# A change to a kernel

A Trainium2 kernel in Tile for eight cores. Each change is traced through the code before it is run; then its result is given, and at the end why.

## The inputs

From the reference program:

~~~python
kernel_name = 'mk_conv_preact_d2_conv_nhwc128_6dbc7b'
~~~

The reference program's inputs, by name, type and shape, before any split over the cores:

~~~text
x: bfloat16 [1, 256, 256, 128]
L0_conv_mask: bfloat16 [1, 256, 256]
L0_conv_gamma: bfloat16 [128]
L0_conv_beta: bfloat16 [128]
L0_conv_Wq: bfloat16 [128, 256]
L0_conv_Wk: bfloat16 [128, 256]
L0_conv_Wv: bfloat16 [128, 256]
L0_conv_Wb: bfloat16 [128, 4]
L0_conv_Wu: bfloat16 [128, 256]
L0_conv_bu: bfloat16 [256]
L0_conv_Wo: bfloat16 [256, 128]
L0_conv_bo: bfloat16 [128]
L1_conv_w_in: bfloat16 [512, 128]
L1_conv_conv_w: bfloat16 [256, 1, 3, 3]
L1_conv_conv_b: bfloat16 [256]
L1_conv_x_proj_w: bfloat16 [4, 40, 256]
L1_conv_dt_w: bfloat16 [4, 256, 8]
L1_conv_dt_b: bfloat16 [4, 256]
L1_conv_A_logs: bfloat16 [1024, 16]
L1_conv_Ds: bfloat16 [1024]
L1_conv_ln_w: bfloat16 [256]
L1_conv_ln_b: bfloat16 [256]
L1_conv_w_out: bfloat16 [128, 256]
~~~

## The kernel

This version passes the check below. Parts that the changes do not touch are left out, as marked.

~~~python
import numpy as np
import concourse.bass as bass
from concourse import mybir
from concourse.kernels.custom_comms import mesh
bf = mybir.dt.bfloat16
f32 = mybir.dt.float32
i32 = mybir.dt.int32
OP = mybir.AluOpType
AF = mybir.ActivationFunctionType
AX = mybir.AxisListType
GROUPS = [list(range(8))]
PSUM = bass.MemoryType.PSUM
DRAM = bass.MemoryType.DRAM
def input_shard_spec():
    k8 = ("core_a", "core_b", "hbm")
    k4 = ("core_a", "core_b")
    return {
        "x": (None, k8, None, None),
        "L1_conv_x_proj_w": (k4, None, None),
        "L1_conv_dt_w": (k4, "hbm", None),
        "L1_conv_dt_b": (k4, "hbm"),
        "L1_conv_A_logs": (k8, None),
        "L1_conv_Ds": (k8,),
    }
def tile_plan():
# ... lines 26 to 31 left out
    tiles = [[] for _ in range(8)]
    for n, (a, b, turned) in enumerate(quads):
        t0 = (a, 15 - b) if turned else (a, b)
        A, B = t0
# ... lines 36 to 38 left out
    return tiles
def seen_as(j, k):
    if j < 28:
        gray = (0, 1, 3, 2)
        return (j // 4) * 4 + gray[gray[j % 4] ^ k]
    if j < 30:
        return 28 + ((j - 28) ^ (k >> 1))
    return 30 + ((j - 30) ^ ((k & 1) ^ (k >> 1)))
def kernel(tc, ins, outs):
# ... lines 48 to 52 left out
    tiles = tile_plan()
# ... lines 54 to 68 left out
        for j, (A, B) in enumerate(tiles[r]):
            own_np[r, 3 * j : 3 * j + 3] = [16 * (B % 8), 16 * A, B // 8]
    own_d = nc.inline_tensor(own_np, name="own_table")
    xg = nc.dram_tensor("xg", [128, 256, 2, 128], bf)
    pb_all = nc.dram_tensor("pb_all", [8, 4, 8192], bf)
    ys = nc.dram_tensor("ys", [128, 8, 8192], bf)
    yr = nc.dram_tensor("yr", [128, 8, 8192], bf)
    xod = nc.dram_tensor("xod", [128, 4, 2048], bf)
    dg = [nc.dram_tensor(f"dg{i}", [4, 32 * 8208], bf) for i in range(2)]
    x_in = ins["x"]
    W = {n[3:] if n.startswith("L0_") else n[8:]: a for n, a in ins.items() if n != "x"}
    V, S, P, T = nc.vector, nc.scalar, nc.gpsimd, nc.tensor
    with tc.tile_pool(name="const", bufs=1) as cp, tc.tile_pool(name="l1c", bufs=1) as kp:
        identf = cp.tile([128, 128], f32, name="identf")
        nc.sync.dma_start(identf[:], eye_d[:, :])
        ident = cp.tile([128, 128], bf, name="ident")
        V.tensor_copy(ident[:], identf[:])
        grp = cp.tile([128, 128], f32, name="grp")
        nc.sync.dma_start(grp[:], grp_d[:, :])
        mhalf = cp.tile([128, 64], f32, name="mhalf")
        V.memset(mhalf[:], -0.5)
        ones = cp.tile([128, 128], bf, name="ones")
        V.memset(ones[:], 1.0)
        onesf = cp.tile([128, 128], f32, name="onesf")
        V.memset(onesf[:], 1.0)
        ones256 = cp.tile([128, 128], bf, name="ones256")
        V.memset(ones256[:], 1.0 / 256.0)
        epsc = cp.tile([128, 1], f32, name="epsc")
        V.memset(epsc[:], 1e-5)
        r2 = cp.tile([128, 1], f32, name="r2")
        b2 = cp.tile([128, 1], f32, name="b2")
        def group_norm_affine(pool, psum, blocks, rt, bt, eps, tag):
            gram = psum.tile([128, 512], f32, name="gram", tag="gram")
            n = len(blocks)
            for i, blk in enumerate(blocks):
                T.matmul(gram[:, 0:128], blk, blk, start=(i == 0), stop=(i == n - 1))
            gsum = psum.tile([128, 512], f32, name="gsum", tag="gsum")
            for i, blk in enumerate(blocks):
                T.matmul(gsum[:, 0:1], blk, ones[:, 0:1], start=(i == 0), stop=(i == n - 1))
            st = pool.tile([128, 2], f32, name="st" + tag)
            dg = pool.tile([128, 128], f32, name="dg" + tag)
            V.tensor_copy(st[:, 0:1], gsum[:, 0:1])
            V.tensor_tensor(dg[:], gram[:, 0:128], identf[:], OP.mult)
            V.reduce_sum(st[:, 1:2], dg[:], axis=AX.X)
            sg = pool.tile([128, 8, 2], f32, name="sg" + tag)
            mesh.tile_mesh_allgather_device(tc, sg[:], st[:], "R p f -> S p R f", replica_groups=GROUPS)
            tot = pool.tile([128, 2], f32, name="tot" + tag)
            V.reduce_sum(tot[:], sg[:].rearrange("p r f -> p f r"), axis=AX.X)
            mps = psum.tile([128, 512], f32, name="mps", tag="gsum")
            T.matmul(mps[:, 0:2], grp[:], tot[:], start=True, stop=True)
            mv = pool.tile([128, 2], f32, name="mv" + tag)
            V.tensor_copy(mv[:], mps[:, 0:2])
            sq = pool.tile([128, 1], f32, name="sq" + tag)
            V.tensor_tensor(sq[:], mv[:, 0:1], mv[:, 0:1], OP.mult)
            va = pool.tile([128, 1], f32, name="va" + tag)
            V.tensor_tensor(va[:], mv[:, 1:2], sq[:], OP.subtract)
            vb = pool.tile([128, 1], f32, name="vb" + tag)
            V.tensor_scalar(vb[:], va[:], 0.0, eps, OP.max, OP.add)
            P.tensor_tensor(rt[:], vb[:], mhalf[:, 0:1], OP.pow)
            V.scalar_tensor_tensor(bt[:], mv[:, 0:1], -1.0, rt[:], OP.mult, OP.mult)
        sel = kp.tile([128, 4, 128], bf, name="sel")
        wc = kp.tile([128, 9, 256], bf, name="wc")
        wx = kp.tile([128, 2, 96], bf, name="wx")
        dtw = kp.tile([8, 128], bf, name="dtw")
        sv = kp.tile([128, 8], f32, name="sv")
        negA = kp.tile([128, 16], f32, name="negA")
        dsd = kp.tile([128, 128], bf, name="dsd")
        wz = kp.tile([128, 256], bf, name="wz")
        wout = kp.tile([128, 2, 128], bf, name="wout")
        lnw = kp.tile([128, 4], f32, name="lnw")
        with tc.tile_pool(name="l0", bufs=1) as lp, tc.tile_pool(name="l0w", bufs=2) as wp:
            xt = lp.tile([128, 64, 128], bf, name="xt")
# ... lines 141 to 145 left out
            wq = lp.tile([128, 256], bf, name="wq")
            wk = lp.tile([128, 256], bf, name="wk")
            wv = lp.tile([128, 256], bf, name="wv")
            wu = lp.tile([128, 256], bf, name="wu")
            wb = lp.tile([128, 4], bf, name="wb")
            wo = lp.tile([128, 2, 128], bf, name="wo")
# ... lines 152 to 155 left out
            bo = lp.tile([1, 128], bf, name="bo")
            nc.scalar.dma_start(bo[:], W["conv_bo"].rearrange("(o c) -> o c", o=1))
            small = lp.tile([128, 4], bf, name="small")
# ... lines 159 to 161 left out
            smallf = lp.tile([128, 4], f32, name="smallf")
            V.tensor_copy(smallf[:], small[:])
            hbu = lp.tile([128, 2], f32, name="hbu")
            V.tensor_scalar(hbu[:], smallf[:, 2:4], 0.5, None, OP.mult)
            mfull = lp.tile([128, 2, 256], bf, name="mfull")
            nc.scalar.dma_start(mfull[:], W["conv_mask"][0].rearrange("(b p) v -> p b v", p=128))
            mown = lp.tile([32, 256], bf, name="mown")
# ... lines 169 to 171 left out
            r1 = lp.tile([128, 1], f32, name="r1")
            b1 = lp.tile([128, 1], f32, name="b1")
            xnT = lp.tile([128, 8192], bf, name="xnT")
            bias = lp.tile([128, 2, 4, 256], bf, name="bias")
            mT = lp.tile([128, 32, 2], f32, name="mT")
            x2 = lp.tile([128, 64, 128], bf, name="x2")
            with tc.tile_pool(name="l0pa", bufs=1, space=PSUM) as pa:
                group_norm_affine(lp, pa, [xt[:, i, :] for i in range(64)], r1, b1, 1e-5, "a")
                rb = lp.tile([128, 128], bf, name="rb")
                bb = lp.tile([128, 128], bf, name="bb")
                for src, dst in ((r1, rb), (b1, bb)):
                    rw = wp.tile([128, 128], f32, name="rw")
                    V.tensor_scalar(rw[:], onesf[:], src[:], None, OP.mult)
                    rp = pa.tile([128, 512], f32, name="rp", tag="gsum")
                    T.matmul(rp[:, 0:128], rw[:], identf[:], start=True, stop=True)
                    V.tensor_copy(dst[:], rp[:, 0:128])
                for b in range(2):
                    mp = pa.tile([128, 512], f32, name="mp", tag="gram")
                    T.matmul(mp[:, 0:32], mown[:, 128 * b : 128 * b + 128], ident[0:32, 0:32], start=True, stop=True)
                    V.tensor_copy(mT[:, :, b], mp[:, 0:32])
                st6 = lp.tile([128, 64, 6], f32, name="st6")
                mv = lp.tile([128, 64, 2], f32, name="mv")
                for q in range(8):
                    sl = slice(8 * q, 8 * q + 8)
                    x1 = wp.tile([128, 8, 128], bf, name="x1")
# ... lines 197 to 201 left out
                rs = lp.tile([128, 64], f32, name="rs")
                S.activation(rs[:], mv[:, :, 1], AF.Abs_reciprocal_sqrt, bias=epsc[:])
                nm = lp.tile([128, 64], f32, name="nm")
                V.scalar_tensor_tensor(nm[:], mv[:, :, 0], -1.0, rs[:], OP.mult, OP.mult)
                for q in range(16):
                    xn = wp.tile([128, 4, 128], bf, name="xn", bufs=3)
# ... lines 208 to 215 left out
                    tp = pa.tile([128, 512], bf, name="tp", tag="tp", bufs=2)
# ... lines 217 to 221 left out
                pbT = lp.tile([4, 8192], bf, name="pbT")
                for q in range(16):
                    pp = pa.tile([4, 512], f32, name="pp", tag="pp", bufs=2)
# ... lines 225 to 229 left out
                with (
                    tc.tile_pool(name="pre", bufs=1) as qp,
                    tc.tile_pool(name="prep", bufs=1, space=PSUM) as pq,
                ):
                    self32 = qp.tile([128, 512], f32, name="self32")
                    nc.sync.dma_start(self32[:], sel_d[bass.ds(kdir, 1), :, :].rearrange("o p f -> (o p) f"))
                    V.tensor_copy(sel[:].rearrange("p a b -> p (a b)"), self32[:])
                    wi = qp.tile([128, 2, 128], bf, name="wi")
                    cwt = qp.tile([128, 2, 9], bf, name="cwt")
                    cbt = qp.tile([128, 2], bf, name="cbt")
                    xpw = qp.tile([40, 2, 128], bf, name="xpw")
# ... lines 241 to 249 left out
                    cwv = qp.tile([128, 4, 18], f32, name="cwv")
# ... lines 251 to 259 left out
                    cws = qp.tile([128, 18], f32, name="cws")
                    nc.sync.dma_start(cws[:], cwv[:, bass.ds(kdir, 1), :].rearrange("p o t -> p (o t)"))
                    V.tensor_copy(sv[:, 0:2], cbt[:])
                    for hf in range(2):
                        for t in range(9):
                            ws = qp.tile([128, 128], bf, name="ws", bufs=2)
                            V.tensor_scalar(ws[:], wi[:, hf, :], cws[:, 9 * hf + t : 9 * hf + t + 1], None, OP.mult)
                            wps = pq.tile([128, 128], bf, name="wps", bufs=2)
# ... lines 268 to 270 left out
                    for hf in range(2):
                        xps = pq.tile([128, 128], bf, name="wps", bufs=2)
                        T.transpose(xps[:, 0:40], xpw[:, hf, :], ident[0:40, 0:40])
                        V.tensor_copy(wx[:, hf, 0:8], xps[:, 0:8])
                        V.tensor_copy(wx[:, hf, 48:64], xps[:, 8:24])
                        V.tensor_copy(wx[:, hf, 32:48], xps[:, 24:40])
                    dtl = qp.tile([128, 8], bf, name="dtl")
                    nc.sync.dma_start(dtl[:], W["dt_w"][0])
                    dps = pq.tile([128, 128], bf, name="wps", bufs=2)
                    T.transpose(dps[0:8, :], dtl[:], ident[:])
                    V.tensor_copy(dtw[:], dps[0:8, :])
                    sb_ = qp.tile([128, 8], bf, name="sb_")
# ... lines 283 to 289 left out
                    al = qp.tile([128, 16], bf, name="al")
                    nc.sync.dma_start(al[:], W["A_logs"][:, :])
                    ea = qp.tile([128, 16], f32, name="ea")
                    S.activation(ea[:], al[:], AF.Exp)
                    V.tensor_scalar(negA[:], ea[:], -1.0, None, OP.mult)
                    wzl = qp.tile([128, 2, 128], bf, name="wzl")
                    nc.sync.dma_start(wzl[:], W["w_in"][256:512, :].rearrange("(h d) c -> d h c", d=128))
                    wol = qp.tile([128, 256], bf, name="wol")
                    nc.sync.dma_start(wol[:], W["w_out"][:, :])
                    for hf in range(2):
                        zps = pq.tile([128, 128], bf, name="wps", bufs=2)
                        T.transpose(zps[:], wzl[:, hf, :], ident[:])
                        V.tensor_copy(wz[:, 128 * hf : 128 * hf + 128], zps[:])
                        ops_ = pq.tile([128, 128], bf, name="wps", bufs=2)
                        T.transpose(ops_[:], wol[:, 128 * hf : 128 * hf + 128], ident[:])
                        V.tensor_copy(wout[:, hf, :], ops_[:])
                pbs = lp.tile([128, 2, 4, 256], bf, name="pbs")
# ... lines 307 to 311 left out
                mb = lp.tile([128, 2, 256], f32, name="mb")
# ... lines 313 to 319 left out
            with (
                tc.tile_pool(name="l0pb", bufs=1, space=PSUM) as pb,
                tc.tile_pool(name="l0q", bufs=4) as rq,
                tc.tile_pool(name="l0r", bufs=3) as rp_,
            ):
                rows, units = {}, {}
                def project(row, kinds):
                    r = rows.setdefault(row, {})
                    xr = xnT[:, 256 * row : 256 * row + 256]
                    for kind, w in kinds:
                        pr = pb.tile([128, 2, 256], f32, name="pr", tag="pr", bufs=2)
                        for b in range(2):
                            if kind == "v":
                                T.matmul(pr[:, b, :], xr[:, 128 * b : 128 * b + 128], w[:], start=True, stop=True)
                            else:
                                T.matmul(pr[:, b, :], w[:, 128 * b : 128 * b + 128], xr, start=True, stop=True)
                        r["p" + kind] = pr
                def settle(row, kinds):
                    r = rows[row]
                    for kind in kinds:
                        pr = r.pop("p" + kind)
                        dst = rq.tile([128, 2, 256], bf, name=kind + "T")
# ... lines 342 to 351 left out
                def attend(m):
                    qb, r = m % 2, rows[m // 2]
                    sc = pb.tile([128, 4, 256], f32, name="sc", tag="sc", bufs=2)
# ... lines 355 to 366 left out
                def exps(m):
                    un = units[m]
                    un["ngm"] = rp_.tile([128, 4], f32, name="ngm")
                    V.tensor_reduce(un["ngm"][:], un["sc"][:], axis=AX.X, op=OP.max, negate=True)
                    un["E"] = rp_.tile([128, 4, 256], bf, name="E")
                    un["sm"] = rp_.tile([128, 4], f32, name="sm")
                    for h in range(4):
                        S.activation(
                            un["E"][:, h, :], un["sc"][:, h, :], AF.Exp, bias=un["ngm"][:, h : h + 1],
                            accum_out=un["sm"][:, h : h + 1],
                        )
                def normalise(m):
                    un = units[m]
                    ri = rp_.tile([128, 4], f32, name="ri")
                    V.reciprocal(ri[:], un["sm"][:])
                    un["En"] = rp_.tile([128, 4, 256], bf, name="En")
                    P.tensor_tensor(un["En"][:], un["E"][:], ri[:].unsqueeze(2).to_broadcast([128, 4, 256]), OP.mult)
                def turn(m):
                    un = units[m]
                    un["et"] = pb.tile([128, 8, 128], bf, name="et", tag="et", bufs=1)
                    for h in range(4):
                        for b in range(2):
                            T.transpose(un["et"][:, 2 * h + b, :], un["En"][:, h, 128 * b : 128 * b + 128], ident[:])
                def turned(m):
                    un = units[m]
                    un["ets"] = rp_.tile([128, 8, 128], bf, name="ets")
                    if m % 2 == 0:
                        V.tensor_copy(un["ets"][:], un["et"][:])
                    else:
                        S.copy(un["ets"][:], un["et"][:])
                def values(m):
                    un, r, qb = units[m], rows[m // 2], m % 2
                    ov = pb.tile([128, 2, 128], f32, name="ov", tag="of", bufs=1)
                    for h in range(4):
                        for b in range(2):
                            T.matmul(
                                ov[64 * (h % 2) : 64 * (h % 2) + 64, h // 2, :],
                                r["v"][:, b, 64 * h : 64 * h + 64], un["ets"][:, 2 * (2 * (h % 2) + h // 2) + b, :],
                                start=(b == 0), stop=(b == 1),
                            )
                    un["og"] = rp_.tile([128, 2, 128], bf, name="og")
                    V.scalar_tensor_tensor(
                        un["og"][:], r["u"][:, :, 128 * qb : 128 * qb + 128], 1.0, ov[:], OP.add, OP.mult
                    )
                def combine(m):
                    og = units.pop(m)["og"]
                    fo = pb.tile([128, 128], f32, name="fo", tag="of", bufs=1)
# ... lines 414 to 426 left out
                ET = mybir.EngineType
                with tc.manual_schedule(engines={ET.DVE, ET.Pool, ET.Activation, ET.PE}):
# ... lines 429 to 433 left out
                    for t in range(-1, 64 + 4):
                        if t == 4:
                            zer = rq.tile([128, 8208], bf, name="zer", bufs=1)
# ... lines 437 to 462 left out
            with tc.tile_pool(name="l0pc", bufs=1, space=PSUM) as pc:
                group_norm_affine(lp, pc, [x2[:, i, :] for i in range(64)], r2, b2, 1e-5, "b")
        def exchange(g):
            sl = slice(2048 * g, 2048 * g + 2048)
            mesh.tile_mesh_alltoall_device(tc, yr[:, :, sl], ys[:, :, sl], replica_groups=GROUPS)
        scan_phase(tc, nc, dict(
            xg=xg, ys=ys, sel=sel, wc=wc, wx=wx, dtw=dtw, sv=sv, negA=negA, dsd=dsd,
            ident=ident, r2=r2, b2=b2, rev=rev, where=where, dg=dg, own_d=own_d, pid=pid, xod=xod,
            ready=[max(t[0] for tl in tiles for t in tl[8 * g : 8 * g + 8]) for g in range(4)], exchange=exchange,
        ))
        final_phase(tc, nc, dict(
            xod=xod, yr=yr, ident=ident, ones256=ones256, wz=wz, wout=wout, lnw=lnw, r2=r2, b2=b2,
            epsc=epsc, tiles=tiles, out=outs[0],
        ))
def scan_phase(tc, nc, e):
    V, S, P, T = nc.vector, nc.scalar, nc.gpsimd, nc.tensor
    dg = e["dg"]
    xg, ys, sel, wc, wx, dtw, sv = e["xg"], e["ys"], e["sel"], e["wc"], e["wx"], e["dtw"], e["sv"]
    negA, dsd, ident = e["negA"], e["dsd"], e["ident"]
    r2, b2, rev, where = e["r2"], e["b2"], e["rev"], e["where"]
    NCH = 32
    NU = NCH * 32
    ET = mybir.EngineType
    with (
        tc.tile_pool(name="fix", bufs=1) as fx,
        tc.tile_pool(name="ld", bufs=1) as ld,
        tc.tile_pool(name="xcvp", bufs=3) as xp,
        tc.tile_pool(name="chk", bufs=2) as ck,
        tc.tile_pool(name="tmp", bufs=1) as tm,
        tc.tile_pool(name="eap", bufs=6) as ep,
        tc.tile_pool(name="cgp", bufs=5) as gp,
        tc.tile_pool(name="rows", bufs=2, space=DRAM) as dr,
        tc.tile_pool(name="pu", bufs=2, space=PSUM) as pu,
        tc.tile_pool(name="py", bufs=1, space=PSUM) as py,
        tc.tile_pool(name="pc", bufs=1, space=PSUM) as pc,
        tc.tile_pool(name="pp", bufs=1, space=PSUM) as pp,
    ):
        pads = [fx.tile([128, 10, 258], bf, name=f"pad{i}") for i in range(2)]
        for p_ in pads:
            P.memset(p_[:], 0.0)
        hs = [[fx.tile([128, 1028], bf, name=f"h{i}_{j}") for j in range(6)] for i in range(2)]
# ... lines 504 to 508 left out
        units = {}
        def at(step, fn, first=False):
            todo.setdefault(step, ([], []))[0 if first else 1].append(fn)
        tab = fx.tile([1, 96], i32, name="tab")
        nc.sync.dma_start(tab[:], e["own_d"][bass.ds(e["pid"], 1), :])
        def own_tile(j):
            p0 = nc.sync.value_load(tab[0:1, 3 * j : 3 * j + 1], min_val=0, max_val=112)
            s0 = nc.sync.value_load(tab[0:1, 3 * j + 1 : 3 * j + 2], min_val=0, max_val=240)
            b0 = nc.sync.value_load(tab[0:1, 3 * j + 2 : 3 * j + 3], min_val=0, max_val=1)
            jj = j % 8
            nc.sync.dma_start(
                e["xod"][16 * jj : 16 * jj + 16, j // 8].rearrange("h (w c) -> h w c", w=16),
                xg[bass.ds(p0, 16), bass.ds(s0, 16), bass.ds(b0, 1), :].rearrange("w h o c -> h w (o c)"),
            )
        for j in range(32):
            at(100 + 16 * j, lambda j=j: own_tile(j))
        def load_lines(g):
            xr = ld.tile([128, 8, 2, 128], bf, name="xr")
            xc = ld.tile([128, 8, 2, 128], bf, name="xc")
            nc.sync.dma_start(xr[:], xg[:, bass.ds(rev * (248 - 16 * g) + 8 * g, 8), :, :])
            f0, r0 = 8 * g, 248 - 8 * g
            p0 = rev * (r0 % 128 - f0 % 128) + f0 % 128
            bk = rev * (r0 // 128 - f0 // 128) + f0 // 128
            nc.sync.dma_start(
                xc[:], xg[bass.ds(p0, 8), :, bass.ds(bk, 1), :].rearrange("w (hb h) o c -> h w hb (o c)", hb=2)
            )
            lines[g] = (xr, xc)
        def light(step, pe, act):
            hold = {}
            def first():
                hold["t"] = pe()
            at(step, first)
            at(step + 1, lambda: act(hold["t"]), first=True)
        def orient(g, q):
            def pe():
                xr, xc = lines[g]
                if q % 2 and 32 * g - 81 + 2 * q < -8:
                    tp = pc.tile([128, 512], f32, name="cps")[:, :].rearrange("p (a b t) -> p a b t", a=2, b=2)
                else:
                    tp = pp.tile([128, 2, 2, 128], f32, name="tp", tag="pp")[:, :, :, :]
                for jj in range(2):
                    for b in range(2):
                        j = 2 * q + jj
                        o = tp[:, jj, b, :]
                        T.matmul(o, xr[:, j, b, :], sel[:, 0, :], start=True, stop=False)
                        T.matmul(o, xr[:, 7 - j, 1 - b, :], sel[:, 1, :], start=False, stop=False)
                        T.matmul(o, xc[:, j, b, :], sel[:, 2, :], start=False, stop=False)
                        T.matmul(o, xc[:, 7 - j, 1 - b, :], sel[:, 3, :], start=False, stop=True)
                return tp
            def act(tp):
                pad, prev = pads[g % 2], pads[(g + 1) % 2]
                S.activation(
                    pad[:, 1 + 2 * q : 3 + 2 * q, 1:257], tp.rearrange("p a b t -> p a (b t)"),
                    AF.Identity, bias=b2[:], scale=r2[:],
                )
                if q == 0 and g > 0:
                    S.copy(pad[:, 0, :], prev[:, 8, :])
                    S.copy(prev[:, 9, :], pad[:, 1, :])
                if q == 3 and g == NCH - 1:
                    V.memset(pad[:, 9, :], 0.0)
            return pe, act
        def conv(c, grp, part):
            s, hf = divmod(grp, 2)
            ch = chunks[c]
            if grp == 0 and part == 0:
                ch["xcv"] = xp.tile([128, 2, 2048], bf, name="xcv")
            if part == 0:
                if 32 * c - 69 + 4 * grp < -8:
                    ch["cps"] = pu.tile([128, 2, 512], f32, name="u")[:, 0, :]
                else:
                    ch["cps"] = pc.tile([128, 512], f32, name="cps")[:, :]
            cps, pad = ch["cps"], pads[c % 2]
            for t in (3 * part, 3 * part + 1, 3 * part + 2):
                lo, po = divmod(t, 3)
                T.matmul(
                    cps.rearrange("p (a b) -> p a b", a=2), wc[:, t, 128 * hf : 128 * hf + 128],
                    pad[:, 2 * s + lo : 2 * s + lo + 2, po : po + 256], start=(t == 0), stop=(t == 8),
                )
        def conv_out(c, grp):
            s, hf = divmod(grp, 2)
            ch = chunks[c]
            S.activation(
                ch["xcv"][:, hf, 512 * s : 512 * s + 512], ch["cps"], AF.Identity, bias=sv[:, hf : hf + 1]
            )
        def silu(c):
            f = chunks[c]["xcv"][:].rearrange("p a b -> p (a b)")
            for q in range(4):
                S.activation(f[:, 1024 * q : 1024 * q + 1024], f[:, 1024 * q : 1024 * q + 1024], AF.Silu)
        def proj(c, s):
            ch = chunks[c]
            def pe():
                if s == 0:
                    ch["rw"] = tm.tile([48, 2048], bf, name="rw")
                xps = pp.tile([128, 512], f32, name="xps", tag="pp")
                for hf in range(2):
                    T.matmul(
                        xps[0:48, :], wx[:, hf, 0:48], ch["xcv"][:, hf, 512 * s : 512 * s + 512],
                        start=(hf == 0), stop=(hf == 1),
                    )
                return xps
            def act(xps):
                S.copy(ch["rw"][:, 512 * s : 512 * s + 512], xps[0:48, :])
                if s == 3:
                    ch["cd"] = dr.tile([16, 2048], bf, name="cd")
                    nc.sync.dma_start(ch["cd"][:], ch["rw"][32:48, :])
            return pe, act
        def tokens_b(c):
            ch = chunks[c]
            def pe():
                bp = pp.tile([128, 512], f32, name="bp", tag="pp")
                for b in range(16):
                    for hf in range(2):
                        T.matmul(
                            bp[:, 16 * b : 16 * b + 16],
                            ch["xcv"][:, hf, b::16],
                            wx[:, hf, 48:64], start=(hf == 0), stop=(hf == 1),
                        )
                return bp
            def act(bp):
                ch["bts"] = ck.tile([128, 16, 16], bf, name="bts")
                S.copy(ch["bts"][:].rearrange("p a b -> p (a b)"), bp[:, 0:256])
                for g in range(4):
                    nc.sync.dma_start(
                        dg[c % 2][g].rearrange("(p x) -> p x", x=8208)[:, 0:8192]
                        .rearrange("p (b x) -> p b x", x=512)[:, :, 0:16],
                        ch["bts"][32 * g : 32 * g + 32],
                    )
            return pe, act
        def delta(c, s):
            ch = chunks[c]
            def pe():
                dps = pp.tile([128, 512], f32, name="dps", tag="pp")
                T.matmul(dps[:], dtw[:], ch["rw"][0:8, 512 * s : 512 * s + 512], start=True, stop=True)
                return dps
            def act(dps):
                if s == 0:
                    ch["dl"] = ck.tile([128, 2048], f32, name="dl")
                S.activation(ch["dl"][:, 512 * s : 512 * s + 512], dps[:], AF.Identity, bias=sv[:, 2:3])
            return pe, act
        def softplus(c):
            dl = chunks[c]["dl"]
            for q in range(2):
                S.activation(dl[:, 1024 * q : 1024 * q + 1024], dl[:, 1024 * q : 1024 * q + 1024], AF.Softplus)
        def delta_x(c, s):
            ch = chunks[c]
            if s == 0:
                ch["dx"] = tm.tile([128, 2048], bf, name="dx")
            sl = slice(512 * s, 512 * s + 512)
            P.tensor_tensor(ch["dx"][:, sl], ch["dl"][:, sl], ch["xcv"][:, 0, sl], OP.mult)
        def turn(c, s):
            ch = chunks[c]
            def pe():
                tq = pp.tile([128, 4, 128], bf, name="tq", tag="pp")
                for b in range(4):
                    T.transpose(
                        tq[:, b, :],
                        ch["dx"][:, 4 * s + b :: 16], ident[:],
                    )
                return tq
            def act(tq):
                if s == 0:
                    ch["dxT"] = ck.tile([128, 16, 128], bf, name="dxT")
                S.copy(ch["dxT"][:, 4 * s : 4 * s + 4, :], tq[:])
            return pe, act
        def diagonals(c):
            ch = chunks[c]
            ch["D"] = ck.tile([128, 16, 32, 16], bf, name="D")
            for g in range(4):
                nc.sync.dma_start(
                    ch["D"][32 * g : 32 * g + 32].rearrange("p b c n -> p (b c n)"),
                    dg[c % 2][g, 0:262144].rearrange("(p x) -> p x", x=8192),
                )
        for c in range(NCH):
            s0 = 32 * c
            at(s0 - 92, lambda c=c: load_lines(c))
            for q in range(4):
                light(s0 - 81 + 2 * q, *orient(c, q))
                light(s0 - 31 + q, *proj(c, q))
                light(s0 - 25 + q, *delta(c, q))
                at(s0 - (17, 15, 14, 12)[q], lambda c=c, q=q: delta_x(c, q))
                light(s0 - 10 + q, *turn(c, q))
            light(s0 - 27, *tokens_b(c))
            for grp in range(8):
                for part in range(3):
                    at(s0 - 69 + 4 * grp + part, lambda c=c, grp=grp, part=part: conv(c, grp, part))
                at(s0 - 69 + 4 * grp + 3, lambda c=c, grp=grp: conv_out(c, grp), first=True)
            at(-1 if c == 1 else s0 - 37, lambda c=c: silu(c))
            at(s0 - 21, lambda c=c: softplus(c))
            at(s0 - 20, lambda c=c: diagonals(c))
        def fetch(k):
            c, hf, n = k // 32, k // 16 % 2, k % 16
            ch = chunks[c]
            ct = ep.tile([128, 1024], bf, name="ct")
            nc.sync.dma_start(ct[:], ch["cd"][n, 1024 * hf : 1024 * hf + 1024].partition_broadcast(128))
            ea = ep.tile([128, 1024], bf, name="ea")
            S.activation(ea[:], ch["dl"][:, 1024 * hf : 1024 * hf + 1024], AF.Exp, scale=negA[:, n : n + 1])
            units[k] = dict(ct=ct, ea=ea)
        def inputs(k):
            c, hf, n = k // 32, k // 16 % 2, k % 16
            ch = chunks[c]
            u = pu.tile([128, 2, 512], f32, name="u")
# ... lines 710 to 718 left out
        def scan(k):
            n = k % 16
            un = units[k]
            par, slot, off = k // 16 % 2, n % 6, 4 - n // 6
            h = hs[par][slot]
            V.tensor_tensor_scan(
                h[:, off : off + 1024], un["ea"][:], un["u"][:].rearrange("p a b -> p (a b)"),
                hs[1 - par][slot][:, off + 1023 : off + 1024], OP.mult, OP.add,
            )
            cg = gp.tile([128, 1024], bf, name="cg")
            P.tensor_tensor(cg[:], h[:, off : off + 1024], un["ct"][:], OP.mult)
            un["cg"] = cg
        acc = {}
        def output(k):
            c, hf, n = k // 32, k // 16 % 2, k % 16
            if n == 0:
                yp = py.tile([128, 1024], f32, name="yp")
# ... lines 736 to 748 left out
            if n == 15:
                if c % 2 == 0 and hf == 0:
                    acc["yt"] = tm.tile([128, 16, 16, 16], bf, name="yt")
# ... lines 752 to 757 left out
                if c % 2 == 1 and hf == 1:
                    for B in range(16):
                        r, j = where[(c // 2, B)]
                        nc.sync.dma_start(
                            ys[:, r, 256 * j : 256 * j + 256], yt[:, B].rearrange("p l q -> p (l q)")
                        )
                    for g in range(4):
                        if e["ready"][g] == c // 2:
                            e["exchange"](g)
        with tc.manual_schedule(engines={ET.DVE, ET.Pool, ET.Activation, ET.PE, ET.SP}):
            for k in range(-92, NU + 5):
                early, late = todo.pop(k, ((), ()))
                for fn in early:
                    fn()
# ... lines 772 to 782 left out
def final_phase(tc, nc, e):
    V, S, P, T = nc.vector, nc.scalar, nc.gpsimd, nc.tensor
    xod, yr, ident, ones256, epsc = e["xod"], e["yr"], e["ident"], e["ones256"], e["epsc"]
    wz, wout, lnw, r2, b2 = e["wz"], e["wout"], e["lnw"], e["r2"], e["b2"]
    tiles, out = e["tiles"], e["out"]
    with (
        tc.tile_pool(name="fin", bufs=1) as fp,
        tc.tile_pool(name="fyl", bufs=3) as fy,
        tc.tile_pool(name="fgp", bufs=1) as fgp,
        tc.tile_pool(name="fw", bufs=2) as fw,
        tc.tile_pool(name="fps", bufs=2, space=PSUM) as ps,
    ):
        xo = fp.tile([128, 4, 16, 128], bf, name="xo")
        nc.sync.dma_start(xo[:].rearrange("p g w c -> p g (w c)"), xod[:, :, :])
        yls = {}
        def load_y(q):
            yls[q] = fy.tile([128, 8, 4, 256], bf, name="yl")
            nc.sync.dma_start(
                yls[q][:].rearrange("p r j t -> p r (j t)"), yr[:, :, 1024 * q : 1024 * q + 1024]
            )
        for q in range(3):
            load_y(q)
        zT = fp.tile([128, 2, 4, 16, 8, 16], bf, name="zT")
        fins = {}
        row, col = 16 * 256 * 128, 16 * 128
        def write_out(g, fg):
            n = 0
            for r in range(8):
                for jj in range(0, 8, 2):
                    A, B = tiles[r][8 * g + jj]
                    C, D = tiles[r][8 * g + jj + 1]
                    base = out[0, 16 * A : 16 * A + 16, 16 * B : 16 * B + 16, :]
                    dst = bass.AP(
                        base.tensor, base.offset, [[(C - A) * row + (D - B) * col, 2], [256 * 128, 16], [1, col]]
                    )
                    eng = nc.scalar if g == 3 and n % 2 else nc.sync
                    eng.dma_start(
                        dst, fg[16 * jj : 16 * jj + 32, r, :]
                    )
                    n += 1
        def z_in(i):
            g, w0 = divmod(i, 4)
            tp = ps.tile([128, 512], bf, name="tp", tag="b")
            for w in range(4):
                T.transpose(tp[:, 128 * w : 128 * w + 128], xo[:, g, 4 * w0 + w, :], ident[:])
            xoT = fw.tile([128, 512], bf, name="xoT")
            V.tensor_scalar(xoT[:], tp[:], r2[:], b2[:], OP.mult, OP.add)
            return xoT
        def z_out(i, xoT):
            g, w0 = divmod(i, 4)
            for hf in range(2):
                zp = ps.tile([128, 512], f32, name="zp", tag="a")
                T.matmul(zp[:], wz[:, 128 * hf : 128 * hf + 128], xoT[:], start=True, stop=True)
                S.activation(
                    zT[:, hf, g, 4 * w0 : 4 * w0 + 4].rearrange("p w j h -> p (w j h)"), zp[:], AF.Silu
                )
        st = [dict() for _ in range(16)]
        yzs = {}
        def sum_directions(t):
            g, jp = divmod(t, 4)
            q = t // 2
            yl = yls[q]
            yp = ps.tile([128, 2, 2, 256], f32, name="yp", tag="yp")
            for hf in range(2):
                for jt in range(2):
                    j = 2 * t + jt
                    for k in range(4):
                        src = yl[:, 2 * k + hf, seen_as(j, k) - 4 * q, :]
                        if k >= 2:
                            src = src[:, ::-1]
                        if k % 2 == 0:
                            src = src.rearrange("p (l q) -> p q l", l=16)
                        else:
                            src = src.rearrange("p (l q) -> p l q", l=16)
                        T.matmul(
                            yp[:, hf, jt, :].rearrange("p (w h) -> p w h", w=16), ident[:], src,
                            start=(k == 0), stop=(k == 3),
                        )
            ysb = fw.tile([128, 2, 512], bf, name="ysb")
            S.copy(ysb[:], yp[:].rearrange("p f j t -> p f (j t)"))
            st[t]["ysb"] = ysb
            if t % 2 == 1 and q + 3 < 8:
                load_y(q + 3)
        def centre(t):
            ysb = st[t].pop("ysb")
            mp = ps.tile([128, 512], f32, name="mp", tag="a")
            for hf in range(2):
                T.matmul(mp[:], ones256[:], ysb[:, hf, :], start=(hf == 0), stop=(hf == 1))
            yc = fw.tile([128, 2, 512], bf, name="yc", bufs=3)
            for hf in range(2):
                V.tensor_tensor(yc[:, hf, :], ysb[:, hf, :], mp[:], OP.subtract)
            sq = fw.tile([128, 2, 512], bf, name="sq")
            V.tensor_tensor(sq[:], yc[:], yc[:], OP.mult)
            st[t].update(yc=yc, sq=sq)
        def spread(t):
            sq = st[t].pop("sq")
            vp = ps.tile([128, 512], f32, name="vp", tag="a")
            for hf in range(2):
                T.matmul(vp[:], ones256[:], sq[:, hf, :], start=(hf == 0), stop=(hf == 1))
            rs = fw.tile([128, 512], bf, name="rs")
            S.activation(rs[:], vp[:], AF.Abs_reciprocal_sqrt, bias=epsc[:])
            st[t]["rs"] = rs
        def gate(t):
            g, jp = divmod(t, 4)
            if jp == 0:
                yzs[g] = fw.tile([128, 2, 16, 8, 16], bf, name="yz")
            yz, yc, rs = yzs[g], st[t].pop("yc"), st[t].pop("rs")
            yn = fw.tile([128, 2, 512], bf, name="yn")
            V.tensor_tensor(yn[:], yc[:], rs[:].unsqueeze(1).to_broadcast([128, 2, 512]), OP.mult)
            for hf in range(2):
                V.tensor_scalar(
                    yn[:, hf, :], yn[:, hf, :], lnw[:, hf : hf + 1], lnw[:, 2 + hf : 3 + hf], OP.mult, OP.add
                )
                for jt in range(2):
                    P.tensor_tensor(
                        yz[:, hf, :, 2 * jp + jt, :],
                        yn[:, hf, 256 * jt : 256 * jt + 256].rearrange("p (w h) -> p w h", w=16),
                        zT[:, hf, g, :, 2 * jp + jt, :], OP.mult,
                    )
        def project_out(g, w0):
            if w0 == 0:
                fins[g] = fw.tile([128, 16, 128], bf, name="fin")
            op = ps.tile([128, 4, 128], f32, name="op", tag="b")
            for w in range(4):
                for hf in range(2):
                    T.matmul(
                        op[:, w, :], yzs[g][:, hf, 4 * w0 + w].rearrange("p j h -> p (j h)"), e["wout"][:, hf, :],
                        start=(hf == 0), stop=(hf == 1),
                    )
            V.tensor_tensor(fins[g][:, 4 * w0 : 4 * w0 + 4, :], op[:], xo[:, g, 4 * w0 : 4 * w0 + 4, :], OP.add)
            if w0 == 3:
                fg = fgp.tile([128, 8, 2048], bf, name="fg")
                mesh.tile_mesh_allgather_device(
                    tc, fg[:], fins[g][:].rearrange("p w c -> p (w c)"), "R p f -> S p R f", replica_groups=GROUPS,
                )
                write_out(g, fg)
        ET = mybir.EngineType
        with tc.manual_schedule(engines={ET.DVE, ET.Pool, ET.PE}):
            xt = None
            for i in range(17):
                nxt = z_in(i) if i < 16 else None
                if i > 0:
                    z_out(i - 1, xt)
                xt = nxt
            for t in range(16 + 6):
# ... lines 928 to 933 left out
                if 0 <= t - 3 < 16:
                    gate(t - 3)
# ... lines 936 to 940 left out
~~~

## The check

Each version is built for the chip and then run in the instruction-level simulator with its race detector on. The run must end, and the outputs must be finite and agree with the reference within bounds. A version can fail by a data race, a semaphore race, a deadlock, NaN or inf, wrong values, a read of memory that it has not written, or a refusal by the build. The simulator fills memory that was never written with NaN and refuses most reads of bytes that still belong to an earlier tile. Tile gives a tile its slot at its first write; tiles of one tag take their slots in the order in which the code first writes them, while other ready work may be reordered; a deadlock over slots is found when the kernel is built.

## Change 1, to the kernel above

~~~diff
--- before.py
+++ after.py
@@ -71,8 +71,8 @@
     own_d = nc.inline_tensor(own_np, name="own_table")
     xg = nc.dram_tensor("xg", [128, 256, 2, 128], bf)
     pb_all = nc.dram_tensor("pb_all", [8, 4, 8192], bf)
-    ys = nc.dram_tensor("ys", [128, 8, 8192], bf)
-    yr = nc.dram_tensor("yr", [128, 8, 8192], bf)
+    ys = [nc.dram_tensor(f"ys{g}", [128, 8, 2048], bf) for g in range(4)]
+    yr = [nc.dram_tensor(f"yr{g}", [128, 8, 2048], bf) for g in range(2)]
     xod = nc.dram_tensor("xod", [128, 4, 2048], bf)
     dg = [nc.dram_tensor(f"dg{i}", [4, 32 * 8208], bf) for i in range(2)]
     x_in = ins["x"]
@@ -272,7 +272,7 @@
                         xps = pq.tile([128, 128], bf, name="wps", bufs=2)
                         T.transpose(xps[:, 0:40], xpw[:, hf, :], ident[0:40, 0:40])
                         V.tensor_copy(wx[:, hf, 0:8], xps[:, 0:8])
-                        V.tensor_copy(wx[:, hf, 48:64], xps[:, 8:24])
+                        V.tensor_copy(wx[:, hf, 64:80], xps[:, 8:24])
                         V.tensor_copy(wx[:, hf, 32:48], xps[:, 24:40])
                     dtl = qp.tile([128, 8], bf, name="dtl")
                     nc.sync.dma_start(dtl[:], W["dt_w"][0])
@@ -462,17 +462,16 @@
                             values(t - 3)
             with tc.tile_pool(name="l0pc", bufs=1, space=PSUM) as pc:
                 group_norm_affine(lp, pc, [x2[:, i, :] for i in range(64)], r2, b2, 1e-5, "b")
-        def exchange(g):
-            sl = slice(2048 * g, 2048 * g + 2048)
-            mesh.tile_mesh_alltoall_device(tc, yr[:, :, sl], ys[:, :, sl], replica_groups=GROUPS)
+        def exchange(g, dst):
+            mesh.tile_mesh_alltoall_device(tc, dst, ys[g][:, :, :], replica_groups=GROUPS)
         scan_phase(tc, nc, dict(
             xg=xg, ys=ys, sel=sel, wc=wc, wx=wx, dtw=dtw, sv=sv, negA=negA, dsd=dsd,
             ident=ident, r2=r2, b2=b2, rev=rev, where=where, dg=dg, own_d=own_d, pid=pid, xod=xod,
-            ready=[max(t[0] for tl in tiles for t in tl[8 * g : 8 * g + 8]) for g in range(4)], exchange=exchange,
+            ready=[max(t[0] for tl in tiles for t in tl[8 * g : 8 * g + 8]) for g in range(4)], exchange=exchange, yr=yr,
         ))
         final_phase(tc, nc, dict(
             xod=xod, yr=yr, ident=ident, ones256=ones256, wz=wz, wout=wout, lnw=lnw, r2=r2, b2=b2,
-            epsc=epsc, tiles=tiles, out=outs[0],
+            epsc=epsc, tiles=tiles, out=outs[0], exchange=exchange,
         ))
 def scan_phase(tc, nc, e):
     V, S, P, T = nc.vector, nc.scalar, nc.gpsimd, nc.tensor
@@ -542,7 +541,7 @@
         def orient(g, q):
             def pe():
                 xr, xc = lines[g]
-                if q % 2 and 32 * g - 81 + 2 * q < -8:
+                if q % 2 and 32 * g - 82 + 2 * q < -8:
                     tp = pc.tile([128, 512], f32, name="cps")[:, :].rearrange("p (a b t) -> p a b t", a=2, b=2)
                 else:
                     tp = pp.tile([128, 2, 2, 128], f32, name="tp", tag="pp")[:, :, :, :]
@@ -598,16 +597,16 @@
             ch = chunks[c]
             def pe():
                 if s == 0:
-                    ch["rw"] = tm.tile([48, 2048], bf, name="rw")
+                    ch["rw"] = tm.tile([80, 2048], bf, name="rw")
                 xps = pp.tile([128, 512], f32, name="xps", tag="pp")
                 for hf in range(2):
                     T.matmul(
-                        xps[0:48, :], wx[:, hf, 0:48], ch["xcv"][:, hf, 512 * s : 512 * s + 512],
+                        xps[0:80, :], wx[:, hf, 0:80], ch["xcv"][:, hf, 512 * s : 512 * s + 512],
                         start=(hf == 0), stop=(hf == 1),
                     )
                 return xps
             def act(xps):
-                S.copy(ch["rw"][:, 512 * s : 512 * s + 512], xps[0:48, :])
+                S.copy(ch["rw"][:, 512 * s : 512 * s + 512], xps[0:80, :])
                 if s == 3:
                     ch["cd"] = dr.tile([16, 2048], bf, name="cd")
                     nc.sync.dma_start(ch["cd"][:], ch["rw"][32:48, :])
@@ -617,12 +616,10 @@
             def pe():
                 bp = pp.tile([128, 512], f32, name="bp", tag="pp")
                 for b in range(16):
-                    for hf in range(2):
-                        T.matmul(
-                            bp[:, 16 * b : 16 * b + 16],
-                            ch["xcv"][:, hf, b::16],
-                            wx[:, hf, 48:64], start=(hf == 0), stop=(hf == 1),
-                        )
+                    T.matmul(
+                        bp[:, 16 * b : 16 * b + 16], ch["rw"][64:80, b::16], ident[64:80, 64:80],
+                        start=True, stop=True,
+                    )
                 return bp
             def act(bp):
                 ch["bts"] = ck.tile([128, 16, 16], bf, name="bts")
@@ -682,19 +679,19 @@
             s0 = 32 * c
             at(s0 - 92, lambda c=c: load_lines(c))
             for q in range(4):
-                light(s0 - 81 + 2 * q, *orient(c, q))
-                light(s0 - 31 + q, *proj(c, q))
-                light(s0 - 25 + q, *delta(c, q))
-                at(s0 - (17, 15, 14, 12)[q], lambda c=c, q=q: delta_x(c, q))
+                light(s0 - 82 + 2 * q, *orient(c, q))
+                light(s0 - (31, 30, 29, 27)[q], *proj(c, q))
+                light(s0 - 24 + q, *delta(c, q))
+                at(s0 - (17, 16, 14, 13)[q], lambda c=c, q=q: delta_x(c, q))
                 light(s0 - 10 + q, *turn(c, q))
-            light(s0 - 27, *tokens_b(c))
+            light(s0 - 26, *tokens_b(c))
             for grp in range(8):
                 for part in range(3):
                     at(s0 - 69 + 4 * grp + part, lambda c=c, grp=grp, part=part: conv(c, grp, part))
                 at(s0 - 69 + 4 * grp + 3, lambda c=c, grp=grp: conv_out(c, grp), first=True)
             at(-1 if c == 1 else s0 - 37, lambda c=c: silu(c))
-            at(s0 - 21, lambda c=c: softplus(c))
-            at(s0 - 20, lambda c=c: diagonals(c))
+            at(s0 - 20, lambda c=c: softplus(c))
+            at(s0 - 19, lambda c=c: diagonals(c))
         def fetch(k):
             c, hf, n = k // 32, k // 16 % 2, k % 16
             ch = chunks[c]
@@ -759,11 +756,11 @@
                     for B in range(16):
                         r, j = where[(c // 2, B)]
                         nc.sync.dma_start(
-                            ys[:, r, 256 * j : 256 * j + 256], yt[:, B].rearrange("p l q -> p (l q)")
+                            ys[j // 8][:, r, 256 * (j % 8) : 256 * (j % 8) + 256], yt[:, B].rearrange("p l q -> p (l q)")
                         )
-                    for g in range(4):
+                    for g in range(2):
                         if e["ready"][g] == c // 2:
-                            e["exchange"](g)
+                            e["exchange"](g, e["yr"][g][:, :, :])
         with tc.manual_schedule(engines={ET.DVE, ET.Pool, ET.Activation, ET.PE, ET.SP}):
             for k in range(-92, NU + 5):
                 early, late = todo.pop(k, ((), ()))
@@ -787,7 +784,7 @@
     tiles, out = e["tiles"], e["out"]
     with (
         tc.tile_pool(name="fin", bufs=1) as fp,
-        tc.tile_pool(name="fyl", bufs=3) as fy,
+        tc.tile_pool(name="fyl", bufs=2) as fy,
         tc.tile_pool(name="fgp", bufs=1) as fgp,
         tc.tile_pool(name="fw", bufs=2) as fw,
         tc.tile_pool(name="fps", bufs=2, space=PSUM) as ps,
@@ -795,14 +792,16 @@
         xo = fp.tile([128, 4, 16, 128], bf, name="xo")
         nc.sync.dma_start(xo[:].rearrange("p g w c -> p g (w c)"), xod[:, :, :])
         yls = {}
-        def load_y(q):
-            yls[q] = fy.tile([128, 8, 4, 256], bf, name="yl")
-            nc.sync.dma_start(
-                yls[q][:].rearrange("p r j t -> p r (j t)"), yr[:, :, 1024 * q : 1024 * q + 1024]
-            )
-        for q in range(3):
-            load_y(q)
-        zT = fp.tile([128, 2, 4, 16, 8, 16], bf, name="zT")
+        def load_y(g):
+            yls[g] = fy.tile([128, 8, 8, 256], bf, name="yl")
+            flat = yls[g][:].rearrange("p r j t -> p r (j t)")
+            if g < 2:
+                nc.sync.dma_start(flat, yr[g][:, :, :])
+            else:
+                e["exchange"](g, flat)
+        load_y(0)
+        load_y(1)
+        zs = {}
         fins = {}
         row, col = 16 * 256 * 128, 16 * 128
         def write_out(g, fg):
@@ -830,24 +829,25 @@
             return xoT
         def z_out(i, xoT):
             g, w0 = divmod(i, 4)
+            if w0 == 0:
+                zs[g] = fw.tile([128, 2, 16, 8, 16], bf, name="zT")
             for hf in range(2):
                 zp = ps.tile([128, 512], f32, name="zp", tag="a")
                 T.matmul(zp[:], wz[:, 128 * hf : 128 * hf + 128], xoT[:], start=True, stop=True)
                 S.activation(
-                    zT[:, hf, g, 4 * w0 : 4 * w0 + 4].rearrange("p w j h -> p (w j h)"), zp[:], AF.Silu
+                    zs[g][:, hf, 4 * w0 : 4 * w0 + 4].rearrange("p w j h -> p (w j h)"), zp[:], AF.Silu
                 )
         st = [dict() for _ in range(16)]
         yzs = {}
         def sum_directions(t):
             g, jp = divmod(t, 4)
-            q = t // 2
-            yl = yls[q]
+            yl = yls[g]
             yp = ps.tile([128, 2, 2, 256], f32, name="yp", tag="yp")
             for hf in range(2):
                 for jt in range(2):
                     j = 2 * t + jt
                     for k in range(4):
-                        src = yl[:, 2 * k + hf, seen_as(j, k) - 4 * q, :]
+                        src = yl[:, 2 * k + hf, seen_as(j, k) - 8 * g, :]
                         if k >= 2:
                             src = src[:, ::-1]
                         if k % 2 == 0:
@@ -861,8 +861,8 @@
             ysb = fw.tile([128, 2, 512], bf, name="ysb")
             S.copy(ysb[:], yp[:].rearrange("p f j t -> p f (j t)"))
             st[t]["ysb"] = ysb
-            if t % 2 == 1 and q + 3 < 8:
-                load_y(q + 3)
+            if jp == 3 and g < 2:
+                load_y(g + 2)
         def centre(t):
             ysb = st[t].pop("ysb")
             mp = ps.tile([128, 512], f32, name="mp", tag="a")
@@ -882,23 +882,27 @@
             rs = fw.tile([128, 512], bf, name="rs")
             S.activation(rs[:], vp[:], AF.Abs_reciprocal_sqrt, bias=epsc[:])
             st[t]["rs"] = rs
+        def scale(t):
+            yc, rs = st[t].pop("yc"), st[t].pop("rs")
+            yn = fw.tile([128, 2, 512], bf, name="yn")
+            V.tensor_tensor(yn[:], yc[:], rs[:].unsqueeze(1).to_broadcast([128, 2, 512]), OP.mult)
+            ya = fw.tile([128, 2, 512], bf, name="ya")
+            for hf in range(2):
+                S.activation(
+                    ya[:, hf, :], yn[:, hf, :], AF.Identity, bias=lnw[:, 2 + hf : 3 + hf], scale=lnw[:, hf : hf + 1]
+                )
+            st[t]["ya"] = ya
         def gate(t):
             g, jp = divmod(t, 4)
             if jp == 0:
                 yzs[g] = fw.tile([128, 2, 16, 8, 16], bf, name="yz")
-            yz, yc, rs = yzs[g], st[t].pop("yc"), st[t].pop("rs")
-            yn = fw.tile([128, 2, 512], bf, name="yn")
-            V.tensor_tensor(yn[:], yc[:], rs[:].unsqueeze(1).to_broadcast([128, 2, 512]), OP.mult)
+            ya = st[t].pop("ya")
             for hf in range(2):
-                V.tensor_scalar(
-                    yn[:, hf, :], yn[:, hf, :], lnw[:, hf : hf + 1], lnw[:, 2 + hf : 3 + hf], OP.mult, OP.add
-                )
-                for jt in range(2):
-                    P.tensor_tensor(
-                        yz[:, hf, :, 2 * jp + jt, :],
-                        yn[:, hf, 256 * jt : 256 * jt + 256].rearrange("p (w h) -> p w h", w=16),
-                        zT[:, hf, g, :, 2 * jp + jt, :], OP.mult,
-                    )
+                V.tensor_tensor(
+                    yzs[g][:, hf, :, 2 * jp : 2 * jp + 2, :].rearrange("p w j h -> p j w h"),
+                    ya[:, hf, :].rearrange("p (j w h) -> p j w h", j=2, w=16),
+                    zs[g][:, hf, :, 2 * jp : 2 * jp + 2, :].rearrange("p w j h -> p j w h"), OP.mult,
+                )
         def project_out(g, w0):
             if w0 == 0:
                 fins[g] = fw.tile([128, 16, 128], bf, name="fin")
@@ -918,13 +922,15 @@
                 write_out(g, fg)
         ET = mybir.EngineType
         with tc.manual_schedule(engines={ET.DVE, ET.Pool, ET.PE}):
-            xt = None
-            for i in range(17):
-                nxt = z_in(i) if i < 16 else None
-                if i > 0:
-                    z_out(i - 1, xt)
-                xt = nxt
-            for t in range(16 + 6):
+            def gates(g):
+                held = None
+                for i in range(4 * g, 4 * g + 5):
+                    nxt = z_in(i) if i < 4 * g + 4 else None
+                    if held is not None:
+                        z_out(i - 1, held)
+                    held = nxt
+            gates(0)
+            for t in range(16 + 5):
                 if t < 16:
                     sum_directions(t)
                 if 0 <= t - 1 < 16:
@@ -932,7 +938,11 @@
                 if 0 <= t - 2 < 16:
                     spread(t - 2)
                 if 0 <= t - 3 < 16:
-                    gate(t - 3)
+                    scale(t - 3)
+                if 0 <= t - 4 < 16:
+                    gate(t - 4)
+                if t % 4 == 1 and t < 13:
+                    gates(t // 4 + 1)
                 if 8 <= t < 20:
                     project_out((t - 8) // 4, t % 4)
             for w0 in range(4):
~~~

### Trace

1. The diff, in order.
 - `ys` becomes four DRAM tensors [128,8,2048]; `yr` becomes two.
 - The B columns of `wx` move from 48:64 to 64:80.
 - `exchange(g, dst)` takes its destination; `yr` and `exchange` are passed on.
 - `orient` threshold: -81 becomes -82.
 - `proj`: `rw` and `xps` grow to 80 rows. `tokens_b` becomes one matmul from `rw[64:80]` against `ident[64:80, 64:80]`.
 - Steps of orient, proj, delta, delta_x, tokens_b, softplus and diagonals shift.
 - `ys[j // 8]` writes; only exchanges 0 and 1 remain in the scan phase.
 - `fyl` bufs 3 to 2, with `yl` twice as large; exchanges 2 and 3 write SBUF.
 - `zT` is split into `zs[g]`, tag zT in `fw` (bufs=2).
 - `gate` is split into `scale` and `gate`; the Pool products move to DVE.
 - `gates(g)` is interleaved: `gates(0)` before the loop, then `if t % 4 == 1 and t < 13: gates(t // 4 + 1)`. The loop shrinks to 21 trips.

2. `wx` and `rw`. Is a column of `wx[:, hf, 0:80]` unwritten? Printed writes cover 0:8, 32:48 and 64:80. The old read 0:48 already took 8:32, so a left-out line must write those; whether it also fills 48:64 is not printed. Rows 48:64 of `rw` are used by nobody: delta reads 0:8, `cd` reads 32:48, tokens reads 64:80. This stays an open, unseen point and no fault is counted on it.

3. `tokens_b` arithmetic. `ch["rw"][64:80, b::16]` is K=16 by 128 columns; the identity block is 16 by 16; both operands start at partition 64, a legal row group. Output element (m, n) is row 64+n of token b+16m, which is the former product, with its bf16 rounding made earlier and then copied exactly. All 16 matmuls share one row tile in the bank, and each has `start=True` with no accumulation left open, so clearing the bank's bits loses no partial sum. The Trainium skill's PSUM page says that clearing touches bits and not data.

4. Steps and the `pp` pool. It has bufs=1, so only one light tile may be open per step. Modulo 32: orient 14, 16, 18, 20; proj 1, 2, 3, 5; tokens 6; delta 8 to 11; turn 22 to 25. All are distinct, and every act runs early in the next step. At s0-26 the proj act for q=3 is early and the `tokens_b` matmuls are late, so `rw` is complete. At s0-20 the delta act for q=3 is early and softplus is late. delta_x starts at s0-17, ends at s0-13; turn starts at s0-10. Diagonals at s0-19 follow the `dg` write issued at s0-25.

5. `pc` between orient and conv. With odd q and step below -8, the last orient tile in `pc` is at -12, its act at -11. The conv starts are -69+4·grp+32c, so the first at or above -8 is -5. No overlap.
 Pads: orient(c+1) q=0 act is at s0-49, writing row 9 of chunk c; its readers, groups 6 and 7, start at s0-45. The order holds.

6. `ys` and `yr` indices. `ys[j // 8][:, r, 256 * (j % 8) : ...]` spans 0 to 2048. `seen_as` permutes only within fours or pairs, so `seen_as(j, k) - 8 * g` lies in 0..7 for j = 8g..8g+7 (j=31: at most 31-24=7). Exchanges 0 and 1 fire at `ready[g]`; exchanges 2 and 3 come after all of the scan in code order. An SBUF destination for the all-to-all is new; whether the helper takes it is not printed, though the all-gather into `fg` already lands in SBUF.

7. `yl` slots. `load_y(0)` and `load_y(1)` take two slots. `load_y(2)` is written after `sum_directions(3)`, the last reader of `yls[0]`; `load_y(3)` after t=7, the last reader of `yls[1]`. Slots suffice.
 Space: `xo` 16 KiB, `yl` 64, `fg` 32; `fw`: xoT 2, ysb 4, yc 6, sq 4, rs 2, yz 16, yn 4, ya 4, fin 8, zT 16 = 66. With about 11 KiB of constants this is near 189 KiB, well below 208.

8. `gate` operands. The DVE product reads `ya` as [p, j, w, h] and `zs[g]` and `yzs[g]` in the same order: three free dimensions of 2, 16 and 16, all in SBUF. In `scale`, bias and scale are [128,1] f32 operands of ACT. `ya` of t is written in trip t+3 and read in t+4, so bufs=2 holds.

9. `zs` slots: does the third tile find a free one? Tag zT has bufs=2. `gates(0)` writes `zs[0]` before the loop. Trip t=1 runs `gates(1)`, which takes the second slot. Trip t=5 runs `gates(2)`: `z_out(8)` has w0=0 and its `S.activation` is the first write of `zs[2]`, needing the slot of `zs[0]`. The readers of `zs[0]` are `gate(0)` to `gate(3)`, and `gate(t - 4)` places them in trips 4, 5, 6 and 7. So at t=5 two readers are still to come in code order.

10. Can `gate(3)` run ahead of that ACT write? ACT is not in `engines={ET.DVE, ET.Pool, ET.PE}`, so the ACT write might be delayed while other ACT work goes on. PE and DVE keep the written order.
 PE in trip 5 after `spread(3)`: z_in(8), z_in(9), z_out(8) with two `zp`, z_in(10), z_out(9), and so on. `zp` has tag "a" with bufs=2. The two `zp` of z_out(8) occupy both slots, and their readers are the ACT writes to `zs[2]`, which wait. z_out(9) hf=0 needs a third `zp`, so PE stops there.

11. What does DVE need to reach `gate(3)`? DVE order after trip 5 begins: the xoT operations of gates(2), including xoT(11), whose `tp` comes from z_in(11) on PE, after z_out(9). PE order is z_in(8), z_in(9), z_out(8), z_in(10), z_out(9) stalled; z_in(11) precedes z_out(10) but follows z_out(9). So DVE stops at xoT(11), or at the latest at `centre(5)` in trip 6, whose `mp` is also tag "a" and written on PE later still. `gate(2)` and `gate(3)` stand behind both.

12. The cycle: PE's z_out(9) waits for a `zp` slot; that waits for the ACT write of `zs[2]`; that waits for release of `zs[0]`; that waits for `gate(3)` on DVE; DVE waits for PE's z_in(11). Does anything break it? `gate(3)` itself needs only `yc(3)` and `rs(3)`, both fed before gates(2), but the fixed DVE order holds it back. In the old version one `zT` in `fin` held all four groups with no slot to wait for, so this wait is new. The same pattern recurs at t=9 for `zs[3]`.

13. Weighing. The unseen fill of `wx` 48:64 and the SBUF all-to-all remain only possible troubles. The cycle over the zT slots follows from printed lines, on every timing, since PE and DVE are ordered by hand and two zT slots cannot hold three live groups. It is met when slots are assigned, so before any simulated instruction. The forecast is a deadlock found at the build, in trip t=5 of the final phase.

Verdict before the run: it deadlocks (chance of passing: 6 in 100).

### Result

The version deadlocked.

~~~text
concourse.bass_interp.DeadlockException: Deadlock detected!
Tile zT_58077 (needed by I-58080, InstActivation from kernel.py::837) is waiting for a slot of tag 'zT' (without tag= or offset=, a tile's tag is its name) of pool 'fw' (bufs=2); all of that tag's slots are held by zT_57770, zT_57869.
Tile zp_58091 (needed by I-58092, InstMatmult from kernel.py::836) is waiting for a slot of tag 'a' of pool 'fps' (bufs=2); all of that tag's slots are held by zp_58078, zp_58081.
Tile yl_58174 (needed by I-58176, InstRemoteDMABroadcastHostgenTriggerAnt from custom_comms/mesh.py::135) is waiting for a slot of tag 'yl' (without tag= or offset=, a tile's tag is its name) of pool 'fyl' (bufs=2); all of that tag's slots are held by yl_57752, yl_57959.
If the tiles on a line above must be live at the same time, raise bufs= for their tag or give some of them another tag.
Core 0, ins I-58093, InstActivation from kernel.py::837 deadlocked waiting for instruction I-58092, InstMatmult from kernel.py::836 to complete in instruction I-58093
Core 0, ins I-58095, InstMatmult from kernel.py::836 deadlocked waiting for instruction I-58092, InstMatmult from kernel.py::836 to start in instruction I-58095
Core 0, ins I-58096, InstActivation from kernel.py::837 deadlocked waiting for instruction I-58095, InstMatmult from kernel.py::836 to complete in instruction I-58096
Core 0, ins I-58098, InstMatmult from kernel.py::826 deadlocked waiting for instruction I-58095, InstMatmult from kernel.py::836 to start in instruction I-58098
Core 0, ins I-58099, InstMatmult from kernel.py::826 deadlocked waiting for instruction I-58098, InstMatmult from kernel.py::826 to start in instruction I-58099
Core 0, ins I-58100, InstMatmult from kernel.py::826 deadlocked waiting for instruction I-58099, InstMatmult from kernel.py::826 to start in instruction I-58100
Core 0, ins I-58101, InstMatmult from kernel.py::826 deadlocked waiting for instructio
~~~

## Trying a fix

Steps 9 to 12 found this: `zT_58077` is `zs[2]` of trip 5, with `zs[0]` and `zs[1]` holding both slots, and `zp_58091` stalls PE. `gates(g)` must follow the last `gate` of group g-2; trip 7 supplies that without more SBUF.

~~~diff
--- before.py
+++ after.py
@@ -942,5 +942,5 @@
                 if 0 <= t - 4 < 16:
                     gate(t - 4)
-                if t % 4 == 1 and t < 13:
+                if t % 4 == 3 and t < 13:
                     gates(t // 4 + 1)
                 if 8 <= t < 20:
~~~

`gates(1)`, `gates(2)` and `gates(3)` now run in trips 3, 7 and 11, after `gate(3)` and `gate(7)` free the two slots, and before their first readers in trips 8, 12 and 16. No space is added. The `yl` wait should go as well, since `sum_directions(7)` is reached. The remaining risk is a fault hidden so far, chiefly in the all-to-all into SBUF or in the unprinted fill of `wx`. Chance of passing: 82 in 100.

The patched version passed the check.

The run confirms that trips 3, 7 and 11 build and pass; the patched version was not run on a chip. It is a cure: each third tile now follows its slot's last reader. "`gates(g)` must follow the last `gate` of group g-2" holds only with two slots; `bufs=3` would move the bound to group g-3, which trips 1, 5 and 9 keep, but that was not run. `gates(1)` waits for no `gate` in either place, since it takes the second, unused slot. `gates(1)` to `gates(3)` are issued two trips later, which gives up lead over their readers; `gates(0)` stays before the loop. The code shows no other place to mend.

## Why change 1 failed

A slot of a rotating tag is free only after its tile's last reader, so on hand-ordered engines that reader has to stand before the next first write, or be reachable without it. The rule comes from the code and the message. Before the change `zT` did not rotate: it was one tile of `fin` for the whole phase.

The build stops while the instructions are being ordered, so no program exists and nothing reaches a chip.

The trace in hindsight. The forecast was right, and steps 9 to 12 decided it. Step 12 is false in "`gate(3)` itself needs only `yc(3)` and `rs(3)`, both fed before gates(2)": it pops `ya(3)`, which `scale(3)` produces in trip 6, after `gates(2)`, and it also reads `zs[0]`; the cycle stands and is tighter for it. Step 2 rested on left-out lines for the unprinted columns of `wx`, and step 6 left the SBUF all-to-all open; the patched version keeps both, so its pass settles them for the simulator. Step 7's `yl` count holds: that wait followed from the stopped PE and went with it.

To carry over. When a whole-phase buffer becomes a rotating tag inside a hand-ordered loop, list the trip of each slot's last reader and of the next first write, including readers that the same change moved one trip later.
